# A change to a kernel

A Trainium2 kernel in raw Bass. Each change is traced through the code before it is run; then its result is given, and at the end why.

## The inputs

The reference program's inputs, by name, type and shape:

~~~text
L0_attn_x: float32 [2, 1024, 512]
L0_attn_Wq: float32 [512, 512]
L0_attn_bq: float32 [512]
L0_attn_Wk: float32 [512, 512]
L0_attn_bk: float32 [512]
L0_attn_Wv: float32 [512, 512]
L0_attn_bv: float32 [512]
L0_attn_Wo: float32 [512, 512]
L0_attn_bo: float32 [512]
L0_ffn_gate_w: float32 [1792, 512]
L0_ffn_gate_su: float32 [1792, 4]
L0_ffn_gate_sv: float32 [4, 512]
L0_ffn_up_w: float32 [1792, 512]
L0_ffn_up_su: float32 [1792, 4]
L0_ffn_up_sv: float32 [4, 512]
L0_ffn_down_w: float32 [512, 1792]
L0_ffn_down_su: float32 [512, 4]
L0_ffn_down_sv: float32 [4, 1792]
L1_attn_in_proj_w: float32 [10304, 512]
L1_attn_conv_weight: float32 [6144, 4]
L1_attn_conv_bias: float32 [6144]
L1_attn_dt_bias: float32 [64]
L1_attn_A_log: float32 [64]
L1_attn_D: float32 [64]
L1_attn_norm_weight: float32 [4096]
L1_attn_out_proj_w: float32 [512, 4096]
L1_ffn_w_gate_up: float32 [2752, 512]
L1_ffn_w_down: float32 [512, 1376]
~~~

## The kernel

This version passes the check below. Parts that the changes do not touch are left out, as marked.

~~~python
from contextlib import ExitStack
import concourse.bass as bass
from concourse import mybir
ALU = mybir.AluOpType
ACT = mybir.ActivationFunctionType
AX = mybir.AxisListType
F32 = mybir.dt.float32
F32R = mybir.dt.float32r
BF16 = mybir.dt.bfloat16
B, L, D = 2, 1024, 512
P = 128
TT = L // P
KT = D // P
HALF = 512
EPS = 1e-5
NEG = -1e30
AH, HD = 32, 16
QUAD = 4
NQ = AH // QUAD
# ... lines 20 to 26 left out
MH, MP, MN, MG, MK = 64, 64, 128, 8, 4
# ... lines 28 to 32 left out
CPH = HALF // P
# ... lines 34 to 41 left out
def build(nc, x, w_attn, qk_bias, bv, bo, w_ffn0, lr0, lr0_const, w_ffn1,
          w_mamba, w_dt, conv_par, dt_bias, a_log, d_skip, out):
    ctx = ExitStack()
    with ctx:
        def sb(name, shape, dt=F32, stack=ctx):
            return stack.enter_context(nc.sbuf_tensor(name, shape, dt))
        def sem(name):
            return ctx.enter_context(nc.semaphore(name))
        banks = ctx.enter_context(nc.psum_tensor("banks", [P, 8, HALF], F32))
        bank = [banks[:, i, :] for i in range(8)]
        X = sb("X", [P, TT, D])
# ... lines 53 to 58 left out
        after = sb("after", [P, P])
        after_r = sb("after_r", [P, P], F32R)
        quarter = sb("quarter", [P, P])
        half_neg = sb("half_neg", [P, TT])
        stats = sb("stats", [P, 2, TT, 6])
        mv = sb("mv", [P, 2, TT, 2])
        var_eps = sb("var_eps", [P, 2, TT])
        neg_mean = sb("neg_mean", [P, 2, TT])
        rstd = sb("rstd", [P, 2, TT])
        shift = sb("shift", [P, 2, TT])
        with ExitStack() as s:
            sb("under_xn", [P, XN_AT], stack=s)
            xn = sb("xn", [P, 2, D], stack=s)
        with ExitStack() as s:
            sb("under_x_next", [P, TT * AH * VW], stack=s)
            x_next = sb("x_next", [P, TT, D], stack=s)
        with ExitStack() as s:
            V = sb("V", [P, TT, AH, VW], stack=s)
            with ExitStack() as s2:
                stack_q = [sb("stack_q0", [P, QUAD, L], F32R, stack=s2)]
# ... lines 79 to 92 stand in the diff
                mt_hi = sb("mt_hi", [QUAD * TT, P], F32R, stack=s2)
                mt_lo = sb("mt_lo", [QUAD * TT, P], F32R, stack=s2)
                rsum = sb("rsum", [P, CPH, QUAD], stack=s2)
                with ExitStack() as s3:
                    wv_raw = sb("wv_raw", [P, KT, D], stack=s3)
                    wv_hi = sb("wv_hi", [P, KT, D], F32R, stack=s3)
                    wv_lo = sb("wv_lo", [P, KT, D], F32R, stack=s3)
                    bv_sb = sb("bv_sb", [P, D], stack=s3)
                with ExitStack() as s3:
                    stack_q.append(sb("stack_q1", [P, QUAD, L], F32R, stack=s3))
                    stack_k.append(sb("stack_k1", [P, QUAD, L], F32R, stack=s3))
        with ExitStack() as s:
            sb("under_values", [P, TT, AH, VW], stack=s)
            wo_raw = sb("wo_raw", [P, KT, D], stack=s)
            wo_hi = sb("wo_hi", [P, KT, D], F32R, stack=s)
            wo_lo = sb("wo_lo", [P, KT, D], F32R, stack=s)
            bo_sb = sb("bo_sb", [P, D], stack=s)
        with ExitStack() as s:
# ... lines 111 to 118 left out
            sg = sb("sg", [P, 2, HALF], stack=s)
            hf = sb("hf", [P, 2, HALF], stack=s)
            h_hi = [sb(f"h_hi{i}", [P, L], F32R, stack=s) for i in range(2)]
            h_lo = [sb(f"h_lo{i}", [P, L], F32R, stack=s) for i in range(2)]
        with ExitStack() as s:
# ... lines 124 to 126 left out
            with ExitStack() as s2:
# ... lines 128 to 137 left out
                xbc = [sb(f"xbc{i}", [P, CT, HALF], stack=s2) for i in range(2)]
                carry = sb("carry", [P, CT, MK - 1], stack=s2)
                conv = [sb(f"conv{i}", [P, HALF], stack=s2) for i in range(2)]
# ... lines 141 to 165 left out
                ss = sb("ss", [P, 1], stack=s2)
                rg = sb("rg", [P, 1], stack=s2)
                yn = sb("yn", [P, GI], stack=s2)
                yt_hi = sb("yt_hi", [P, XT, P], F32R, stack=s2)
                yt_lo = sb("yt_lo", [P, XT, P], F32R, stack=s2)
        consts_ready = sem("consts_ready")
        phase_end = sem("phase_end")
        held_waits = sem("held_waits")
        x_in = [sem("x_in0"), sem("x_in1")]
        x_kept = [sem("x_kept0"), sem("x_kept1")]
        out_done = [sem("out_done0"), sem("out_done1")]
        var_ready, rstd_ready = [sem("post_var"), sem("pre_var")], [sem("post_rstd"), sem("pre_rstd")]
        y_normed, x_added = sem("y_normed"), sem("x_added")
        xn_ready, xt_done, xt_hi, xt_free = (sem(n) for n in ("xn_ready", "xt_done", "xt_hi", "xt_free"))
        wv_in, wv_ready, v_used = sem("wv_in"), sem("wv_ready"), sem("v_used")
        wo_in, wo_ready, at_done, at_hi, at_free, o_done, o_free = (
            sem(n) for n in ("wo_in", "wo_ready", "at_done", "at_hi", "at_free", "o_done", "o_free"))
# ... lines 183 to 189 stand in the diff
        st_done = [sem("st_done0"), sem("st_done1")]
        exp_done = [sem("exp_done0"), sem("exp_done1")]
        masked = [sem("masked0"), sem("masked1")]
        pv_done, ot_ready, o_zero = sem("pv_done"), sem("ot_ready"), sem("o_zero")
        F = [{n: sem(f"{n}_{i}") for n in (
            "raw_in0", "raw_in1", "lr_const", "lr_zero", "lr_ready", "lr_done", "weff", "w_ready", "g_done", "u_done", "sg_done",
            "hf_done", "hi_done", "h_ready", "dn_done", "dn_used")}
            for i in range(2)]
        dt_turned_mm, dt_turned_ready = sem("dt_turned_mm"), sem("dt_turned_ready")
        dt_w_in, dt_w_ready, dt_mm, dt_sum, dt_soft, dt_a, dt_cs, dt_exp = (
            sem(n) for n in ("dt_w_in", "dt_w_ready", "dt_mm", "dt_sum", "dt_soft", "dt_a", "dt_cs", "dt_exp"))
        m_raw_in = [sem("m_raw_in0"), sem("m_raw_in1")]
        m_hi, m_split, cpar_in = sem("m_hi"), sem("m_split"), sem("cpar_in")
        gt_ready, m_zero = sem("gt_ready"), sem("m_zero")
        proj_done, gate_done = sem("proj_done"), sem("gate_done")
        pre_ready, conv_ready, cth_ready, xbc_ready = (
            sem(n) for n in ("pre_ready", "conv_ready", "cth_ready", "xbc_ready"))
        gate_th, gate_used = sem("gate_th"), sem("gate_used")
        xtr_done, x_tm_ready = sem("xtr_done"), sem("x_tm_ready")
        bc_done, bc_ready = sem("bc_done"), sem("bc_ready")
        au_ready, d_done, decay_ready, m_ready = (sem(n) for n in ("au_ready", "d_done", "decay_ready", "m_ready"))
        pool_x = sem("pool_x")
        inter_done, inter_used, intra_done, y_ready = (
            sem(n) for n in ("inter_done", "inter_used", "intra_done", "y_ready"))
        ss_ready, rg_ready, yn_ready = sem("ss_ready"), sem("rg_ready"), sem("yn_ready")
        yt_done, yt_hi_ready, yt_ready, mo_done, mo_used = (
            sem(n) for n in ("yt_done", "yt_hi_ready", "yt_ready", "mo_done", "mo_used"))
        st_mm, state_ready, state_dec = sem("st_mm"), sem("state_ready"), sem("state_dec")
# ... lines 218 to 221 left out
        def held(eng, semaphore, value):
            eng.wait_ge(semaphore, value)
            eng.sem_inc(held_waits, 1)
        def leave(eng, b, phase):
            eng.drain().then_inc(phase_end, 1)
        def enter(eng, b, phase):
            held(eng, phase_end, START + b * (5 * PHASES) + 5 * phase)
        STEPS = [(s, (j,)) for s in range(2) for j in range(CPH * (s + 1))]
        PIECES = [(h, i, s, min((i + 1) * P - s * HALF, HALF), s == i // CPH)
                  for h in range(QUAD) for i in range(TT) for s in range(i // CPH + 1)]
        NS, NP = len(STEPS), len(PIECES)
        def blocks(n):
            s, keys = STEPS[n]
            at, out = 0, []
            for j in keys:
                lo = max(j * P - s * HALF, 0)
                out.append((j, lo, at, HALF - lo))
                at += HALF - lo
            return out
# ... lines 241 to 249 stand in the diff
                for _ in range(count):
                    if pieces:
                        yield "piece", *pieces.pop(0)
            def project(f, use):
                yield "proj", f, use, 0
                yield "proj", f, use, 1
                yield "proj_hi", f, use
# ... lines 257 to 283 stand in the diff
                        yield "score", t, n, q
                        turning = n == NS - 2 and q < 2 and t + 1 < NQ
                        if n == NS - 2 and q == 1 and t + 1 < NQ:
                            yield "maxima", t + 1
                            yield "maxima_out", t + 1
                        yield from some(0 if turning else 2 if n in (2, 3) and q == 0 else 1)
                    if n > 0:
                        yield "values", t, n - 1
                    if n == 1 and t > 0:
                        yield "turn", t - 1, 1
                        yield "turn_out", t - 1, 1
# ... lines 295 to 302 stand in the diff
        ORDER = list(attention_order())
        RING_USES = [o for o in ORDER if o[0] in ("piece", "values_in", "maxima", "turn") or o[0] == "proj" and o[3] == 0]
        RING_ENDS = [o[:3] for o in ORDER if o[0] in ("piece", "values_in", "maxima", "turn") or o[0] == "proj" and o[3]]
        RING = len(RING_ENDS)
        FREED = {"piece": "piece", "values_in": "values_out", "turn": "turn_out"}
        FREES = [o for o in ORDER if o[0] in FREED.values()]
        FREE = len(FREES)
        def release(use):
            kind, *arg = use
            if kind == "proj":
                return "part_lo_ready", 4 * arg[0] + arg[1] + 1, ORDER.index(("proj_lo", *arg[:2]))
            if kind == "maxima":
                return "mt_ready", arg[0] + 1, ORDER.index(("maxima_out", *arg))
            end = (FREED[kind], *arg)
            return "ring_free", FREES.index(end) + 1, ORDER.index(end)
        def ring_banks():
            last, bank_of, before = {}, {}, {}
            for use in RING_USES:
                started_at = ORDER.index(use)
# ... lines 322 to 324 left out
                bank_of[use[:3]], before[use[:3]] = k, last.get(k)
                last[k] = release(use)
# ... lines 327 to 329 left out
        RING_BANK, BEFORE, FIRST_SCORES = ring_banks()
        FREE_COUNTS = {"part_lo_ready": (part_lo_ready, 16), "mt_ready": (mt_ready, NQ), "ring_free": (ring_free, FREE)}
# ... lines 332 to 343 left out
        def m_uses(last):
            uses = []
            for c in range(TT):
                s = c // CPH
                if not (last and s == 1):
                    uses += [("proj", s * CT + ft) for ft in PROJ_AT[c % CPH]]
                uses.append(("gate", c))
            return uses
        @block.sync
        def _(sp):
            sp.wait_ge(consts_ready, 1)
            def x_half(row, h):
                return x[row].rearrange("(t p) d -> p t d", p=P)[:, h * CPH:(h + 1) * CPH, :]
            for h in range(2):
                sp.dma_start(x_next[:, h * CPH:(h + 1) * CPH, :], x_half(0, h)).then_inc(x_in[h], 16)
            with sp.Fori(0, B) as b:
                enter(sp, b, ATT)
                def load_qk(f):
                    if f > 0:
                        held(sp, wqk_ready, b * 8 + 2 * f)
                    if f > 1:
                        held(sp, part_lo_ready, b * 16 + 4 * (f - 1))
                    sp.dma_start(wqk_raw[:], w_attn[KT + 2 * f:KT + 2 * f + 2].rearrange("n p c -> p n c")
                                 ).then_inc(wqk_in, 16)
                    sp.dma_start(qk_b[:, f % 2, :], qk_bias[f]).then_inc(wqk_in, 16)
                def stack(t):
                    f, par = t // 2, t % 2
                    held(sp, part_hi_ready, b * 16 + 4 * f + 4)
                    held(sp, part_lo_ready, b * 16 + 4 * f + 4)
                    if t >= 4:
                        held(sp, pv_done, b * (NQ * NS) + (t - 3) * NS)
                    for h in range(QUAD):
                        src = slice(HD * (QUAD * par + h), HD * (QUAD * par + h + 1))
                        for dst, which, parts in ((stack_q[f % 2], 0, (part_hi, part_hi, part_lo)),
                                                  (stack_k[f % 2], 1, (part_hi, part_lo, part_hi))):
# ... lines 379 to 385 stand in the diff
                        at = 64 * (t % 2) + ROWS + r
                        sp.dma_start(stack_q[t // 2 % 2][at:at + 1, :, :].bitcast(F32),
                                     part[:].bitcast(F32)).then_inc(mt_in, 16)
                def ones_in(buf):
                    for row in (ROWS, ROWS + 1, 64 + ROWS, 64 + ROWS + 1):
                        sp.dma_start(stack_k[buf][row:row + 1, :, :].bitcast(F32), ones[0:QUAD * TT, :]
                                     ).then_inc(ones_rows, 16)
                load_qk(0)
                sp.dma_start(wv_raw[:], w_attn[0:KT].rearrange("n p c -> p n c")).then_inc(wv_in, 16)
                sp.dma_start(bv_sb[:], bv).then_inc(wv_in, 16)
# ... lines 396 to 421 stand in the diff
                def ffn_loads(i, w, n, lowrank):
                    f = F[i]
                    def load(p, par, first=False, split=None):
                        t = p * 2 + par
                        if not first:
                            held(sp, f["w_ready"], (b * n + t) * 3 - 3 if split is None else b * n * 3 + split)
                        sp.dma_start(f_raw[par][:], w[t].rearrange("m p c -> p m c")).then_inc(f[f"raw_in{par}"], 16)
                        if lowrank:
                            for at in STACK_AT:
                                sp.dma_start(lr_raw[par][at:at + RANK, :], lr0[t]).then_inc(f[f"raw_in{par}"], 16)
                    load(0, 0, True)
                    load(0, 1, True)
                    if i == 1:
                        for h in range(2):
                            sp.dma_start(x_next[:, h * CPH:(h + 1) * CPH, :], x_half(B - 1, h)).then_inc(x_in[h], 16)
                    for par in range(2):
                        load(1, par, split=w_place(par, 2) + 1)
# ... lines 439 to 449 left out
                for dst, src in ((wdt_raw[:], w_dt), (dtb[:], dt_bias), (alog[:], a_log), (dsk[:], d_skip)):
                    sp.dma_start(dst, src).then_inc(dt_w_in, 16)
                leave(sp, b, STEPS_DT)
                def m_load(g, at, use, first=False):
                    if not first:
                        held(sp, m_split, b * (MG * W_PER_G) + use - 1)
# ... lines 456 to 479 left out
        def _(pe):
            pe.wait_ge(consts_ready, 1)
            def three(dst, a_hi, a_lo, w_hi, w_lo, kt, first, last):
                pe.matmul(dst, a_hi(kt), w_hi(kt), start=first, stop=False)
                pe.matmul(dst, a_lo(kt), w_hi(kt), start=False, stop=False)
                return pe.matmul(dst, a_hi(kt), w_lo(kt), start=False, stop=last)
            def tokens(dst, i, w_hi, w_lo, cols=None):
# ... lines 487 to 491 left out
            def features(dst, w_hi, w_lo, s):
                tok = slice(s * HALF, (s + 1) * HALF)
# ... lines 494 to 497 left out
            def norm_turn(e, e_in_row, tiles):
                for i in tiles:
                    src = xn_of(e_in_row, i // CPH)
# ... lines 501 to 503 left out
                    for k in range(KT):
                        r = pe.transpose(bank[4 + i % 2][:, k * P:(k + 1) * P], src[:, i % 2, k * P:(k + 1) * P],
# ... lines 506 to 509 left out
            def factor(b, n, p, par, m, first=False):
# ... lines 511 to 515 left out
                if not (first and m < 2):
# ... lines 517 to 632 left out
            with pe.Fori(0, B) as b:
# ... lines 634 to 636 left out
                def bank_free(freed):
                    if freed is not None:
                        semaphore, per_row = FREE_COUNTS[freed[0]]
                        pe.wait_ge(semaphore, b * per_row + freed[1])
                for what, *arg in ORDER:
                    use = (what, *arg[:2])
                    if what == "proj":
                        f, use_f, part = arg
                        which, tok = use_f // 2, slice(use_f % 2 * HALF, (use_f % 2 + 1) * HALF)
                        if use_f == 0 and part == 0:
                            pe.wait_ge(wqk_ready, b * 8 + 2 * f + 2)
                        if part == 0:
                            bank_free(BEFORE[use])
                        for kt in (2 * part, 2 * part + 1):
                            r = three(bank[RING_BANK[use]][:], lambda k: wqk_hi[:, which, k * P:(k + 1) * P],
                                      lambda k: wqk_lo[:, which, k * P:(k + 1) * P],
                                      lambda k: xhi[:, k, tok], lambda k: xlo[:, k, tok], kt, kt == 0, kt == KT - 1)
                        if part:
                            r.then_inc(ring_done, 1)
                    elif what == "values_in":
                        i, = arg
                        if i == 0:
                            pe.wait_ge(wv_ready, b + 1)
                        bank_free(BEFORE[use])
                        tokens(bank[RING_BANK[use]][:], i, wv_hi, wv_lo).then_inc(ring_done, 1)
                    elif what == "piece":
                        t, n = arg
# ... lines 664 to 670 stand in the diff
                                  start=True, stop=True).then_inc(ring_done, 1)
                    elif what == "maxima":
                        t, = arg
                        pe.wait_ge(mx_ready, b * NQ + t + 1)
                        bank_free(BEFORE[use])
                        pe.transpose(bank[RING_BANK[use]][0:QUAD * TT, 0:P], mx[:, 0, :], ident[:]
                                     ).then_inc(ring_done, 1)
                    elif what == "score":
                        t, n, h = arg
                        s = STEPS[n][0]
                        base, buf = 64 * (t % 2), t // 2 % 2
                        it = b * (NQ * NS) + (t * NS + n)
                        if n == 0 and h == 0 and t % 2 == 0 and t < 4:
                            pe.wait_ge(ones_rows, b * (16 * 8) + 16 * 4 * (t // 2 + 1))
                        if n == 0 and h == 0:
                            pe.wait_ge(mt_in, START + (b * NQ + t + 1) * 32)
                        if n == 0 and t == 0:
# ... lines 688 to 690 left out
                        for j, lo, at, w in blocks(n):
                            r = pe.matmul(bank[h][:, at:at + w],
                                          stack_k[buf][base:base + ROWS + 2, h, j * P:(j + 1) * P],
                                          stack_q[buf][base:base + ROWS + 2, h, s * HALF + lo:(s + 1) * HALF],
# ... lines 695 to 697 left out
                    elif what == "values":
                        t, n = arg
                        s, keys = STEPS[n]
                        it = b * (NQ * NS) + (t * NS + n)
                        if keys[0] == 0:
                            pe.wait_ge(ot_ready, START + b * (2 * NQ) + 2 * t + s)
                        for p in range(2):
                            if keys[-1] * P >= s * HALF:
                                pe.wait_ge(masked[p], b * (NQ * TT) + (t * TT + keys[-1] + 1))
                            else:
                                pe.wait_ge(exp_done[p], START + it + 1)
                        for j, lo, at, w in blocks(n):
                            for h in range(QUAD):
                                r = pe.matmul(bank[6][32 * h:32 * h + VW, lo:HALF], V[:, j, QUAD * t + h, :],
                                              probs[n % 2][:, h, at:at + w], start=j == 0,
# ... lines 713 to 715 left out
                    elif what == "turn":
                        t, s = arg
                        pe.wait_ge(ot_ready, START + b * (2 * NQ) + 2 * t + s + 1)
                        bank_free(BEFORE[use])
                        for k in range(CPH):
                            r = pe.transpose(bank[RING_BANK[use]][:, k * P:(k + 1) * P], ot[:, k * P:(k + 1) * P], ident[:])
# ... lines 722 to 749 left out
                def steps_in(s):
                    tok = slice(s * HALF, (s + 1) * HALF)
# ... lines 752 to 765 left out
                def project(g, s, ft):
                    pe.wait_ge(m_split, b * (MG * W_PER_G) + g * W_PER_G + (ft + 1))
                    features(bank[ft % 2][:], wx_hi[:, ft, :], wx_lo[:, ft, :], s).then_inc(proj_done, 1)
                def bank_read(g, at, uses):
# ... lines 770 to 774 left out
                    if kind == "proj":
# ... lines 776 to 798 left out
                def m_group(g, first, last):
                    uses = m_uses(last)
                    at = 0
                    for c in range(TT):
                        it = (b * MG + g) * TT + c
                        s, ck = c // CPH, slice(c % CPH * P, (c % CPH + 1) * P)
                        start = first and c == 0
# ... lines 806 to 820 left out
                        while uses[at][0] == "proj":
# ... lines 822 to 869 left out
                for ft in range(CT):
# ... lines 871 to 874 left out
                    project(0, 0, ft)
# ... lines 876 to 900 left out
        def _(act):
            act.wait_ge(consts_ready, 1)
            def turned(src):
                return src.rearrange("p (k t) -> p k t", t=P)
# ... lines 905 to 910 left out
            def normed_x(e, e_in_row, tiles):
                src = x_next if e_in_row == 0 else X
                last = tiles[0]
                for i in (*tiles, None):
                    if i is not None:
# ... lines 916 to 920 left out
                        act.activation(dst[:, i % 2, :], src[:, i, :], ACT.Identity, scale=rstd[:, PRE, i:i + 1],
# ... lines 922 to 926 left out
            def ffn(b, i, n):
# ... lines 928 to 932 left out
                def hidden_hi(t, par, s, middle=False):
# ... lines 934 to 937 left out
                    act.copy(h_hi[par][:, s * HALF:(s + 1) * HALF], hf[:, s, :]).then_inc(f["hi_done"], 1)
# ... lines 939 to 966 left out
                    gated(d, 1)
                    hidden_hi(d, d % 2, 1)
                else:
                    e = b * 4 + 4
                    normed_x(e, 0, (0, 1))
                    gated(c, 1)
                    hidden_hi(c, c % 2, 1)
                    normed_x(e, 0, (2, 3))
                    gated(d, 1)
                    hidden_hi(d, d % 2, 1)
                    normed_x(e, 0, half(1))
            normed_x(0, 0, range(TT))
            with act.Fori(0, B) as b:
                enter(act, b, ATT)
                for what, *arg in ORDER:
                    if what == "proj_hi":
                        f, use = arg
# ... lines 984 to 998 stand in the diff
                        w = sum(width for _, _, _, width in blocks(n))
# ... lines 1000 to 1005 stand in the diff
                leave(act, b, ATT)
                enter(act, b, PROJ)
                for i in range(TT):
                    act.wait_ge(at_done, b * TT + i + 1)
                    act.copy(xhi[:, :, i * P:(i + 1) * P], turned(bank[2 + i % 2])).then_inc(at_hi, 1)
                leave(act, b, PROJ)
                normed_y(b * 4 + 0, half(0))
                normed_x(b * 4 + 1, 1, half(0))
                ffn(b, 0, NF0)
                leave(act, b, FFN0)
                normed_x(b * 4 + 2, 2, half(0))
                enter(act, b, STEPS_DT)
                def split_hi(dst, n, g):
                    act.wait_ge(m_raw_in[n % 2], (b * (MG * W_PER_G // 2) + g * (W_PER_G // 2) + n // 2) * 16 + 16)
                    raw = m_raw[:, n % 2, :]
                    if n >= CT + KT:
                        col = CT * (MK + 1) + (n - CT - KT)
# ... lines 1023 to 1025 left out
                def before_conv(src, pi, n, s, first=False):
                    ft, par = n % CT, n % 2
                    act.wait_ge(proj_done, pi + 1)
                    if not first:
                        act.wait_ge(xbc_ready, pi - 1)
                    if not s:
                        act.copy(carry[:, ft, :], src[:, HALF - MK + 1:HALF])
                    o = ft * (MK + 1)
                    act.activation(conv[par][:], src, ACT.Identity, scale=cpar[:, o + MK - 1:o + MK],
# ... lines 1035 to 1047 left out
                def m_group(g, first, last):
# ... lines 1049 to 1058 left out
                    for c in range(TT):
                        it = (b * MG + g) * TT + c
                        start = first and c == 0
# ... lines 1062 to 1070 left out
                        while uses[at][0] == "proj":
# ... lines 1072 to 1096 left out
                        for h in range(HPG):
                            own = slice(h * MP, (h + 1) * MP)
                            r = act.activation(yv[:, own], bank[6][:, own], ACT.Identity, scale=gt[:, EC, c, h:h + 1])
# ... lines 1100 to 1168 left out
                for h in range(2):
                    act.wait_ge(x_added, START + ((b * 4 + 3) * TT + (h + 1) * CPH))
                    own = slice(h * CPH, (h + 1) * CPH)
                    act.dma_start(out[b].rearrange("(t p) d -> p t d", p=P)[:, own, :], X[:, own, :]
                                  ).then_inc(out_done[h], 16)
        @block.vector
        def _(dve):
            dve.wait_ge(consts_ready, 1)
            def stats_of(kind, src, i):
                dve.bn_stats(stats[:, kind, i, :], src[:, i, :])
            def moments(kind, h):
                own = slice(h * CPH, (h + 1) * CPH)
# ... lines 1181 to 1184 left out
                dve.tensor_scalar(neg_mean[:, kind, own], mv[:, kind, own, 0], -1.0, None, ALU.mult)
                dve.tensor_scalar(var_eps[:, kind, own], mv[:, kind, own, 1], EPS, None, ALU.add)
                dve.drain().then_inc(var_ready[kind], 1)
            def moments_y(h, tiles=None):
                dve.drain()
                for i in half(h) if tiles is None else tiles:
                    stats_of(POST, Y, i)
                moments(POST, h)
            def moments_x(e, h):
                for i in half(h):
                    dve.wait_ge(x_added, START + (e * TT + i + 1))
                    stats_of(PRE, X, i)
# ... lines 1197 to 1202 left out
            def add_y(e, tiles):
                for i in tiles:
                    dve.wait_ge(y_normed, e * TT + i + 1)
                    dve.tensor_tensor(X[:, i, :], X[:, i, :], Y[:, i, :], ALU.add).then_inc(x_added, 1)
# ... lines 1207 to 1212 left out
            def ffn(b, i, n, lowrank):
# ... lines 1214 to 1220 left out
                def hidden_lo(t, par, s, middle=False):
                    it = b * n * 2 + (t * 2 + s if middle else g_place(n, t, s))
                    dve.wait_ge(f["hi_done"], it + 1)
                    cols = slice(s * HALF, (s + 1) * HALF)
                    dve.tensor_tensor(h_lo[par][:, cols], hf[:, s, :], h_hi[par][:, cols].bitcast(F32),
# ... lines 1226 to 1249 left out
                if i == 0:
                    dve.wait_ge(x_kept[1], b * 16 + 16)
# ... lines 1252 to 1313 left out
                    norm_lo(e, (4,))
                    gather(d, 4)
                    norm_lo(e, (5,))
                    gather(d, 6)
            for h in range(2):
                dve.wait_ge(x_in[h], 16)
                for i in half(h):
                    stats_of(PRE, x_next, i)
                moments(PRE, h)
            norm_lo(0, range(TT))
            with dve.Fori(0, B) as b:
                enter(dve, b, ATT)
                dve.memset(bank[6], 0.0).then_inc(o_zero, 1)
                dve.memset(V[:, :, :, HD:VW], 1.0)
                held(dve, mask_built, b + 1)
                for what, *arg in ORDER:
                    if what == "proj_lo":
# ... lines 1331 to 1339 stand in the diff
                        if i == 0:
                            dve.wait_ge(wv_in, b * 32 + 32)
                        dve.wait_ge(ring_done, b * RING + RING_ENDS.index(("values_in", i)) + 1)
                        dve.tensor_tensor(V[:, i, :, 0:HD], bank[RING_BANK["values_in", i]].rearrange("p (h d) -> p h d", d=HD),
                                          bv_sb[:].rearrange("p (h d) -> p h d", d=HD), ALU.add
                                          ).then_inc(ring_free, 1)
                        if i == TT - 1:
                            dve.drain().then_inc(v_used, 1)
                    elif what == "piece":
                        t, n = arg
                        h, i, s, cols, diag = PIECES[n]
                        src, col = bank[RING_BANK["piece", t, n]][:, 0:cols], mx[:, s, h * TT + i:h * TT + i + 1]
                        done = b * RING + RING_ENDS.index(("piece", t, n)) + 1
                        if diag:
                            held(dve, ring_done, done)
                            dve.tensor_tensor_reduce(out=src, in0=src, in1=mask_qk[:, HALF - cols:HALF], scale=1.0,
                                                     scalar=NEG, op0=ALU.add, op1=ALU.max, accum_out=col
                                                     ).then_inc(ring_free, 1)
                        else:
                            dve.wait_ge(ring_done, done)
                            dve.tensor_reduce(col, src, AX.X, ALU.max).then_inc(ring_free, 1)
                    elif what == "maxima":
# ... lines 1362 to 1365 left out
                    elif what == "maxima_out":
                        t, = arg
                        dve.wait_ge(ring_done, b * RING + RING_ENDS.index(("maxima", t)) + 1)
                        dve.wait_ge(mt_in, START + (b * NQ + t) * 32)
                        src = bank[RING_BANK["maxima", t]][0:QUAD * TT, 0:P]
                        dve.tensor_scalar(mt_hi[:], src, -1.0, None, ALU.mult)
                        dve.drain()
                        dve.scalar_tensor_tensor(out=mt_lo[:], in0=src, scalar=-1.0, in1=mt_hi[:].bitcast(F32),
                                                 op0=ALU.mult, op1=ALU.subtract
                                                 ).then_inc(mt_ready, 1)
                    elif what == "values":
                        t, n = arg
                        s, keys = STEPS[n]
                        if keys[-1] == CPH * (s + 1) - 1:
                            dve.wait_ge(pv_done, b * (NQ * NS) + (t * NS + n) + 1)
                            dve.tensor_copy(ot[:], bank[6]).then_inc(ot_ready, 1)
                    elif what == "turn_out":
                        t, s = arg
                        dve.wait_ge(ring_done, b * RING + RING_ENDS.index(("turn", t, s)) + 1)
                        o = bank[RING_BANK["turn", t, s]].rearrange("p (k h r) -> p k h r", k=CPH, h=QUAD)
                        dve.reciprocal(rsum[:], o[:, :, :, HD])
                        dve.drain()
                        cols = slice(t * QUAD * HD, (t + 1) * QUAD * HD)
                        dst = Y[:, s * CPH:(s + 1) * CPH, cols].rearrange("p k (h d) -> p k h d", d=HD)
                        dve.tensor_tensor(dst, o[:, :, :, 0:HD],
                                          rsum[:].unsqueeze(3).broadcast_to([P, CPH, QUAD, HD]), ALU.mult
# ... lines 1392 to 1425 left out
                def convolve(src, pi, n, s):
                    ft, par = n % CT, n % 2
                    dve.wait_ge(pre_ready, pi + 1)
                    for k in range(MK - 1):
# ... lines 1430 to 1434 left out
                        rest = conv[par][:, lag:HALF]
                        r = dve.scalar_tensor_tensor(out=rest, in0=src[:, 0:HALF - lag], scalar=cpar[:, o:o + 1],
# ... lines 1437 to 1456 left out
                def gather(it, c, first=False):
                    dve.wait_ge(mo_done, START + it + 1)
                    if first:
# ... lines 1460 to 1470 left out
                def m_group(g, first, last):
# ... lines 1472 to 1477 left out
                    for c in range(TT):
                        it = (b * MG + g) * TT + c
                        start = first and c == 0
# ... lines 1481 to 1483 left out
                        while uses[at][0] == "proj":
# ... lines 1485 to 1515 left out
                        if not start:
                            gather(it - 1, (c - 1) % TT, first)
# ... lines 1518 to 1529 left out
                def steps_copy(s):
                    dve.wait_ge(dt_turned_mm, b * 2 + s + 1)
                    dve.tensor_copy(dt_turned[:, s * HALF:(s + 1) * HALF], bank[6 + s][0:MH, :]
# ... lines 1533 to 1595 left out
        def _(pool):
# ... lines 1597 to 1601 left out
            def select(m, src, op, p_step, x_step, fill):
                pool.affine_select(out=m[:], in_=src[:], compare_op=op, fill=fill, base=0,
# ... lines 1604 to 1617 left out
            def root(kind, e, h):
                own = slice(h * CPH, (h + 1) * CPH)
                pool.wait_ge(var_ready[kind], e * 2 + h + 1)
                pool.tensor_tensor(rstd[:, kind, own], var_eps[:, kind, own], half_neg[:, 0:CPH], ALU.pow)
                pool.drain()
                pool.tensor_tensor(shift[:, kind, own], neg_mean[:, kind, own], rstd[:, kind, own], ALU.mult
                                   ).then_inc(rstd_ready[kind], 1)
            def add_y(e, tiles):
                for i in tiles:
                    pool.wait_ge(y_normed, e * TT + i + 1)
                    pool.tensor_tensor(X[:, i, :], X[:, i, :], Y[:, i, :], ALU.add).then_inc(x_added, 1)
# ... lines 1629 to 1650 left out
            def ffn(b, i, n, lowrank):
# ... lines 1652 to 1659 left out
                def split_tile(p, par, read=None):
                    t = p * 2 + par
                    for m in range(3):
                        if m == 0:
                            held(pool, f["u_done"], b * n * 2 + (t * 2 - 2 if read is None else read))
# ... lines 1665 to 1699 left out
            with pool.Fori(0, B) as b:
# ... lines 1701 to 1703 left out
                pool.affine_select(out=mask_qk[:, HALF - P:HALF], in_=mask_qk[:, HALF - P:HALF],
                                   compare_op=ALU.is_ge, fill=NEG, base=0, pattern=[[-1, P]],
                                   channel_multiplier=1).then_inc(mask_built, 1)
                for what, *arg in ORDER:
                    if what == "proj" and arg[1:] == [0, 0]:
                        f = arg[0]
                        held(pool, wqk_in, (b * (NQ // 2) + f + 1) * 32)
                        if f > 0:
                            held(pool, ring_done, b * RING + RING_ENDS.index(("proj", f - 1, 3)) + 1)
                        split(wqk_hi[:], wqk_lo[:], wqk_raw[:]).then_inc(wqk_ready, 2)
                    elif what == "values_in" and arg == [0]:
                        held(pool, wv_in, b * 32 + 32)
                        split(wv_hi[:], wv_lo[:], wv_raw[:]).then_inc(wv_ready, 1)
                    elif what == "score" and arg[2] % 2:
                        t, n, p = arg[0], arg[1], arg[2] // 2
                        for j, lo, at, w in blocks(n):
                            if j * P < STEPS[n][0] * HALF:
                                continue
                            if at == 0:
                                held(pool, exp_done[p], START + b * (NQ * NS) + (t * NS + n) + 1)
                            own = probs[n % 2][:, 2 * p:2 * p + 2, at:at + P]
                            pool.affine_select(out=own, in_=own, compare_op=ALU.is_ge, fill=0.0, base=0,
                                               pattern=[[0, 2], [1, P]], channel_multiplier=-1
                                               ).then_inc(masked[p], 1)
                        if (t, n, p) == (NQ - 1, NS // 2, 0):
# ... lines 1729 to 1735 left out
                pool.wait_ge(x_kept[0], b * 16 + 16)
# ... lines 1737 to 1760 left out
                def m_group(g, first, last):
                    sm = (b * MG + g) * (TT - 1)
                    for c in range(TT):
# ... lines 1764 to 1776 left out
                        if c == 0 and not first:
# ... lines 1778 to 1835 left out
def kernel(**inputs):
    import numpy as np
    import concourse.bacc as bacc
    from concourse.bass_utils import run_bass_kernel_spmd as run
# ... lines 1840 to 1868 left out
    proj = a["L1_attn_in_proj_w"]
# ... lines 1870 to 1873 left out
    xbc_w = channels(proj[inner:2 * inner + 2 * gn])
    arrays["w_mamba"] = np.concatenate([
        by_out(xbc_w.reshape(-1, D)).reshape(MG, CT, P, D),
        proj[:inner].reshape(MG, GI, KT, P).transpose(0, 2, 3, 1),
        a["L1_attn_out_proj_w"].T.reshape(MG, XT, P, D)], 1)
    arrays["w_dt"] = proj[-MH:].T.reshape(KT, P, MH).transpose(1, 0, 2)
# ... lines 1880 to 1895 left out
~~~

## The check

Each version is built for the chip and then run in the instruction-level simulator with its race detector on. The run must end, and the outputs must be finite and agree with the reference within bounds. A version can fail by a data race, a semaphore race, a deadlock, NaN or inf, wrong values, a read of memory that it has not written, or a refusal by the build. The simulator fills memory that was never written with NaN and refuses most reads of bytes that still belong to an earlier tile.

## Change 1, to the kernel above

~~~diff
--- before.py
+++ after.py
@@ -79,14 +79,16 @@
                 stack_k = [sb("stack_k0", [P, QUAD, L], F32R, stack=s2)]
                 part_hi = [sb("part_hi", [P, 2, L], F32R, stack=s2)[:]]
                 part_lo = [sb("part_lo", [P, 2, L], F32R, stack=s2)[:]]
-                for part, h in ((part_hi, 0), (part_lo, 1)):
-                    own = X[:, h * CPH:(h + 1) * CPH, :].rearrange("p (w u) d -> p w (u d)", w=2)
-                    part.append(own.bitcast(F32R))
                 wqk_raw = sb("wqk_raw", [P, 2, D], stack=s2)
                 wqk_hi = sb("wqk_hi", [P, 2, D], F32R, stack=s2)
                 wqk_lo = sb("wqk_lo", [P, 2, D], F32R, stack=s2)
                 qk_b = sb("qk_b", [P, 2, 2], stack=s2)
                 probs = [sb(f"probs{i}", [P, QUAD, HALF], stack=s2) for i in range(2)]
+                for part, h in ((part_hi, 0), (part_lo, 1)):
+                    part.append(probs[h][:].rearrange("p (w u) d -> p w (u d)", w=2).bitcast(F32R))
+                    part.append(part[0])
+                    own = X[:, h * CPH:(h + 1) * CPH, :].rearrange("p (w u) d -> p w (u d)", w=2)
+                    part.append(own.bitcast(F32R))
                 ot = sb("ot", [P, HALF], stack=s2)
                 mask_qk = sb("mask_qk", [P, HALF], stack=s2)
                 mx = sb("mx", [P, 2, QUAD * TT], stack=s2)
@@ -183,7 +185,7 @@
         wqk_in, wqk_ready, wqk_used = sem("wqk_in"), sem("wqk_ready"), sem("wqk_used")
         ring_done, ring_free = sem("ring_done"), sem("ring_free")
         part_hi_ready, part_lo_ready = sem("part_hi_ready"), sem("part_lo_ready")
-        stacked = [[sem(f"stacked{par}_{h}") for h in range(QUAD)] for par in range(2)]
+        stacked = [[[sem(f"stacked{buf}_{par}_{h}") for h in range(QUAD)] for par in range(2)] for buf in range(2)]
         ones_rows = sem("ones_rows")
         mx_ready, mask_built = sem("mx_ready"), sem("mask_built")
         mt_ready, mt_in = sem("mt_ready"), sem("mt_in")
@@ -241,9 +243,7 @@
         STACKED = 16 * 6
         AHEAD = 6
         MAIN_BANKS, FIRST_BANKS = (4, 5, 7), (4, 5, 7, 0, 1, 2, 3)
-        PROJ_STEPS = {(0, 1): (1, 2), (0, 3): (1, 3)}
-        for t, f in ((1, 2), (3, 3)):
-            PROJ_STEPS.update({(t, 2 * use + 1): (f, use) for use in range(4)})
+        PER_BLOCK = 4
         def attention_order():
             pieces = [(t, n) for t in range(NQ) for n in range(NP)]
             def some(count):
@@ -257,27 +257,30 @@
                 yield "proj_lo", f, use
             for use in range(4):
                 yield from project(0, use)
-            for i in range(2):
+            for i in range(3):
                 yield "values_in", i
                 yield "values_out", i
-            for n in range(NP):
-                if n % 6 == 3 and n < 36:
-                    yield "values_in", 2 + n // 6
-                if n % 6 == 2 and 2 < n < 42:
-                    yield "values_out", 1 + n // 6
-                if n in (36, 40, 43, 46):
-                    yield "proj", 1, int(n > 40), int(n in (40, 46))
-                if n in (40, 46):
-                    yield "proj_hi", 1, int(n > 40)
-                if n == 45:
-                    yield "proj_lo", 1, 0
-                yield from some(1)
-            yield "maxima", 0
-            yield from some(2)
-            yield "maxima_out", 0
-            yield from some(2)
-            yield "proj_lo", 1, 1
-            yield from some(AHEAD - 4)
+            blocks_left = [("values", 3), (1, 0), ("values", 4), (1, 1), ("values", 5), (1, 2), ("values", 6), (1, 3),
+                           ("values", 7), (2, 0), (2, 1), (2, 2), (2, 3), None, (3, 0), (3, 1), (3, 2), (3, 3)]
+            for block_ in blocks_left:
+                if block_ is None:
+                    yield "maxima", 0
+                    yield from some(2)
+                    yield "maxima_out", 0
+                    yield from some(AHEAD - 2)
+                    continue
+                first, second = block_
+                values = first == "values"
+                if values:
+                    yield "values_in", second
+                else:
+                    yield "proj", first, second, 0
+                    yield "proj", first, second, 1
+                    yield "proj_hi", first, second
+                count = min(PER_BLOCK, len(pieces) - (NQ - 1) * NP) if len(pieces) > (NQ - 1) * NP else 0
+                yield from some(min(count, 2))
+                yield ("values_out", second) if values else ("proj_lo", first, second)
+                yield from some(count - min(count, 2))
             for t in range(NQ):
                 for n in range(NS):
                     for q in range(QUAD):
@@ -295,8 +298,6 @@
                     if n == 7:
                         yield "turn", t, 0
                         yield "turn_out", t, 0
-                    if (t, n) in PROJ_STEPS:
-                        yield from project(*PROJ_STEPS[t, n])
                 yield "values", t, NS - 1
             yield "turn", NQ - 1, 1
             yield "turn_out", NQ - 1, 1
@@ -379,7 +380,7 @@
                             for r, part in enumerate(parts):
                                 at = 64 * par + HD * r
                                 sp.dma_start(dst[at:at + HD, h, :].bitcast(F32),
-                                             part[f % 2][src, which, :].bitcast(F32)).then_inc(stacked[par][h], 16)
+                                             part[f][src, which, :].bitcast(F32)).then_inc(stacked[f % 2][par][h], 16)
                 def put_maxima(t):
                     held(sp, mt_ready, b * NQ + t + 1)
                     for r, part in ((0, mt_hi), (1, mt_lo)):
@@ -396,26 +397,27 @@
                 ones_in(0)
                 load_qk(1)
                 stack(0)
+                load_qk(2)
                 stack(1)
-                put_maxima(0)
-                load_qk(2)
+                load_qk(3)
                 held(sp, v_used, b + 1)
                 ones_in(1)
                 stack(2)
-                put_maxima(1)
-                load_qk(3)
-                for t in range(2, NQ):
-                    if t + 1 < NQ:
-                        stack(t + 1)
+                stack(3)
+                put_maxima(0)
+                for t in range(1, NQ):
                     put_maxima(t)
+                    if t + 3 < NQ:
+                        stack(t + 3)
+                    if t + 3 == NQ - 1:
+                        for par in range(2):
+                            for h in range(QUAD):
+                                held(sp, stacked[1][par][h], (b + 1) * (2 * STACKED))
+                        for h in range(2):
+                            sp.dma_start(X[:, h * CPH:(h + 1) * CPH, :], x_half(b, h)).then_inc(x_kept[h], 16)
                 held(sp, pv_done, b * (NQ * NS) + (NQ - 2) * NS)
                 sp.dma_start(wo_raw[:], w_attn[3 * KT:4 * KT].rearrange("n p c -> p n c")).then_inc(wo_in, 16)
                 sp.dma_start(bo_sb[:], bo).then_inc(wo_in, 16)
-                for par in range(2):
-                    for h in range(QUAD):
-                        held(sp, stacked[par][h], (b + 1) * (NQ // 2 * STACKED))
-                for h in range(2):
-                    sp.dma_start(X[:, h * CPH:(h + 1) * CPH, :], x_half(b, h)).then_inc(x_kept[h], 16)
                 leave(sp, b, ATT)
                 enter(sp, b, PROJ)
                 leave(sp, b, PROJ)
@@ -664,7 +666,7 @@
                         h, i, s, cols, _ = PIECES[n]
                         base, buf = 64 * (t % 2), t // 2 % 2
                         if i == 0:
-                            pe.wait_ge(stacked[t % 2][h], (b * (NQ // 2) + t // 2 + 1) * STACKED)
+                            pe.wait_ge(stacked[t // 2 % 2][t % 2][h], (b * 2 + t // 4 + 1) * STACKED)
                         bank_free(BEFORE[use])
                         pe.matmul(bank[RING_BANK[use]][:, 0:cols], stack_q[buf][base:base + ROWS, h, i * P:(i + 1) * P],
                                   stack_k[buf][base:base + ROWS, h, s * HALF:s * HALF + cols],
@@ -984,15 +986,15 @@
                         which, s = use // 2, use % 2
                         if use == 0:
                             act.wait_ge(wqk_in, (b * (NQ // 2) + f + 1) * 32)
-                        if use == 0 and f > 1:
+                        if use == 0 and f == 2:
                             for par in range(2):
                                 for h in range(QUAD):
-                                    act.wait_ge(stacked[par][h], (b * (NQ // 2) + f - 1) * STACKED)
-                        if use == 0 and f == 1:
+                                    act.wait_ge(stacked[0][par][h], (b * 2 + 1) * STACKED)
+                        if use == 0 and f == 3:
                             for h in range(2):
                                 act.wait_ge(out_done[h], START + b * 16)
                         act.wait_ge(ring_done, b * RING + RING_ENDS.index(("proj", f, use)) + 1)
-                        act.activation(part_hi[f % 2][:, which, s * HALF:(s + 1) * HALF], bank[RING_BANK["proj", f, use]],
+                        act.activation(part_hi[f][:, which, s * HALF:(s + 1) * HALF], bank[RING_BANK["proj", f, use]],
                                        ACT.Identity, bias=qk_b[:, f % 2, which:which + 1]).then_inc(part_hi_ready, 1)
                     elif what == "score" and arg[2] % 2:
                         t, n, p = arg[0], arg[1], arg[2] // 2
@@ -1000,6 +1002,10 @@
                         it = b * (NQ * NS) + (t * NS + n)
                         if p == 0 and (t > 0 or n >= 2):
                             act.wait_ge(pv_done, it - 1)
+                        if t == 0 and n < 2 and p == 0:
+                            for par in range(2):
+                                for h in range(QUAD):
+                                    act.wait_ge(stacked[1][par][h], (b * 2 + 1) * STACKED)
                         act.wait_ge(st_done[p], it + 1)
                         act.activation(probs[n % 2][:, 2 * p:2 * p + 2, 0:w], banks[:, 2 * p:2 * p + 2, 0:w],
                                        ACT.Exp, scale=1.0 / HD ** 0.5).then_inc(exp_done[p], 1)
@@ -1331,9 +1337,9 @@
                         f, use = arg
                         which, cols = use // 2, slice(use % 2 * HALF, (use % 2 + 1) * HALF)
                         dve.wait_ge(part_hi_ready, b * 16 + 4 * f + use + 1)
-                        dve.scalar_tensor_tensor(out=part_lo[f % 2][:, which, cols], in0=bank[RING_BANK["proj", f, use]],
+                        dve.scalar_tensor_tensor(out=part_lo[f][:, which, cols], in0=bank[RING_BANK["proj", f, use]],
                                                  scalar=qk_b[:, f % 2, which:which + 1],
-                                                 in1=part_hi[f % 2][:, which, cols].bitcast(F32),
+                                                 in1=part_hi[f][:, which, cols].bitcast(F32),
                                                  op0=ALU.add, op1=ALU.subtract).then_inc(part_lo_ready, 1)
                     elif what == "values_out":
                         i, = arg
~~~

### Trace

1. The hunks in order.
- Views: `part_hi` becomes [own, `probs[0]`, own again, X half 0]. `part_lo` becomes [own, `probs[1]`, own again, X half 1].
- `stacked` gains a buffer index, for 16 semaphores where there were 8.
- `PROJ_STEPS` goes and `PER_BLOCK = 4` comes in. `attention_order` puts all projections before the first score and drops those inside the t loop.
- `stack(t)` reads `part[f]` and increments `stacked[f % 2][par][h]`.
- The sync queue is reordered: loads and stacks run earlier, and the X DMA moves to t = 4.
- PE's piece wait is reindexed.
- ACT's f == 2 and f == 3 waits change, and a new wait precedes the first exps.
- DVE's `proj_lo` indexes `part_lo[f]` and `part_hi[f]`.

2. Views. `probs[h]` is [128, 4, 512]. With w=2 it becomes [128, 2, 1024], the shape of `part_hi[0]` and the expression already used for X. Each view holds 2048 four-byte elements per partition. The operands are SBUF for ACT, DVE and DMA, all legal, and the start partitions are unchanged. `probs` is now allocated before the loop that names it. No allocation grows. The printed semaphores come to 139, plus 8 = 147, below the 256 on the core, of which some are reserved.

3. Order. `PIECES` has 4 heads × (4·1 + 4·2) = 48 entries. The condition `len(pieces) > (NQ - 1) * NP` limits blocks to tile 0. From ("values", 3), twelve blocks take 4 each and reach 48 at (2, 2). Block (2, 3) gets count 0. `None` then yields maxima 0, 2 pieces, maxima_out 0 and 4 pieces, which makes 6 pieces of tile 1. The old text also gave 2+2+2 = 6. Blocks (3, *) find 330 pieces left, not above 336, so count is 0. The main loop takes 48 − 2 + 2 = 48 per tile, so the lead stays 6. `values_in` runs 0..7 once each, and the projections run (0..3, 0..3) in order, so `4 * arg[0] + arg[1] + 1` still equals the `part_lo_ready` count.

4. Does a piece of tile 1 overwrite `mx` under the maxima transpose? PE issues that piece after the transpose, PE matmuls complete in program order, and DVE waits for the piece's `ring_done`. Closed.

5. Ring banks. Proj (3, 3) may hold one of banks 0..3 until `proj_lo`, just before the first score. `release` covers "proj" and gives `part_lo_ready` 16. The pick in `ring_banks` and the waits behind `FIRST_SCORES` are left out. The printed parts are computed from `ORDER`, and at most a few uses are open at once among seven banks.

6. Sync queue, row 0. `load_qk(1)` needs `wqk_ready` 2. `stack(0)` needs part hi and lo at 4. `load_qk(2)` needs `wqk_ready` 4, pool's split for f=1, which needs load 1 and proj (0, 3). `stack(1)` needs 4. `load_qk(3)` needs `wqk_ready` 6 and `part_lo_ready` 8. The split for f=2 needs `wqk_in` 96 from `load_qk(2)` and the end of proj (1, 3). PE reaches (1, 3) through pieces of tile 0, which need `stack(0)`, already issued. Next comes `v_used` (values_out 7 precedes (2, 0)), then `ones_in(1)` and stacks 2 and 3, which need counts 8. `put_maxima(0)` needs `mt_ready` 1. No edge points forward.

7. f = 3 on that queue: the split needs `wqk_in` 128 from `load_qk(3)`, and ACT's f == 2 wait needs stacks 0 and 1, both issued earlier. Does `load_qk(3)` overwrite a live `qk_b[1]`? It holds for `part_lo_ready` 8, after the last f=1 reader. `wqk_raw` is protected by `wqk_ready` 6. ACT's wait for 96 may be executed late, but `load_qk(3)` starts only after pool has seen 96, so load 3 cannot stand in for a missing load 2.

8. Later trips. t=1: `put_maxima(1)`, then `stack(4)` with `pv_done` 12, tile 0 finished. t=2: stack 5 at 24. t=4: stack 7 at 48, tiles 0..3 finished. Pieces of tile 7 are first issued during tile 5 or 6, so the stack is not waiting on its own consumers. `put_maxima(5)` comes after the wait for stack 7's DMAs, which depend on nothing later. No deadlock.

9. Counts. `stacked[1][par][h]` receives f=1 and f=3, six DMAs of 16 each, so 192 per row. PE waits: t=0 gives (2b+1)·96 on buffer 0, t=4 gives (2b+2)·96, t=2 and t=6 likewise on buffer 1. The X wait is (b+1)·192, the full count. Can stack 6 satisfy a wait meant for stack 2? Stack 6 needs `pv_done` 36, and PE has taken stack 2's wait by then. ACT's new wait precedes the exps of tile 0, hence those values. Closed.

10. Buffer reuse, own part: f=2 overwrites f=0. ACT waits 96 on all eight `stacked[0]`, which covers reads of both hi and lo. DVE's lo write follows ACT through `part_hi_ready`. Stacks 4 and 5 read f=2, and no later projection writes that part before the next row's `enter`.

11. Buffer reuse, probs. f=1 hi is in `probs[0]` and lo in `probs[1]`, read by stacks 2 and 3. The first exp writes `probs[0]` at n=0 and `probs[1]` at n=1. ACT first waits `stacked[1][par][h]` at (b·2+1)·96. Its p=1 writes come later in the same queue. Pool masks only after `exp_done`, and PE reads after both. In row 1, f=1 writes follow `enter(act, 1, ATT)`, after the earlier value matmuls.

12. Buffer reuse, X. f=3 writes X after `out_done`, which covers the previous output's read. The old f == 1 wait moved with its first X writer. DVE's X write follows `part_hi_ready`. The X DMA follows both writers through stack 6's holds and all readers through the 192 counts. `x_kept` consumers still wait at b·16+16.

13. Aliases. `stack_q1` and `stack_k1` cover `wv_*`. Stacks 2 and 3 are behind `v_used`, which follows all values matmuls and V additions. `wo_raw` still waits for tiles 0..5 and lies over buffer 0, last used by tile 5.

14. `ones_rows`: can the PE wait for 64 at tile 0 be met by `ones_in(1)`? That set is now issued after `v_used`, well before the first score, instead of after `put_maxima(0)`. The Trainium skill's DMA page says that DMAs on one queue need not complete in order, so 64 does not name the first set strictly. The old order also put no `ones_rows` wait between the sets: `put_maxima(0)` waited only `mt_ready`. The logical looseness is not new, but the window is wider in time. In practice the first four small DMAs precede `stack(0)` and all of tile 0's pieces, so they land long before the second set. This stays open as a detector risk.

15. Weighing. No certain fault was met. The riskiest new access is the exp write into `probs[0]` and `probs[1]` over f=1's parts, closed by `act.wait_ge(stacked[1][par][h], (b * 2 + 1) * STACKED)`. What remains is the `ones_rows` count (a semaphore race if strictly judged) and the unseen bank selection. The forecast is a pass.

Verdict before the run: it passes the check (chance of passing: 77 in 100).

### Result

The version passed the check. It also gave the right result on a Trainium2 chip.

## Why change 1 passed

A near version failed with a semaphore race:

~~~text
SemaphoreRace: SP (I-200) increments semaphore 140:stacked1_0 from 96 to 112 and is not ordered after Activation (I-9477)'s wait for it >= 96, which can be met by SP (I-126) (incremented it to 16), SP (I-127) (incremented it to 32), SP (I-128) (incremented it to 48), SP (I-129) (incremented it to 64), SP (I-130) (incremented it to 80), SP (I-131) (incremented it to 96) and also by SP (I-127) (incremented it to 32), SP (I-128) (incremented it to 48), SP (I-129) (incremented it to 64), SP (I-130) (incremented it to 80), SP (I-131) (incremented it to 96) and this update: on hardware the wait may pass after either.
~~~

From that version to this one:

~~~diff
--- before.py
+++ after.py
@@ -186,5 +186,5 @@
         ring_done, ring_free = sem("ring_done"), sem("ring_free")
         part_hi_ready, part_lo_ready = sem("part_hi_ready"), sem("part_lo_ready")
-        stacked = [[sem(f"stacked{par}_{h}") for h in range(QUAD)] for par in range(2)]
+        stacked = [[[sem(f"stacked{buf}_{par}_{h}") for h in range(QUAD)] for par in range(2)] for buf in range(2)]
         ones_rows = sem("ones_rows")
         mx_ready, mask_built = sem("mx_ready"), sem("mask_built")
@@ -381,5 +381,5 @@
                                 at = 64 * par + HD * r
                                 sp.dma_start(dst[at:at + HD, h, :].bitcast(F32),
-                                             part[f][src, which, :].bitcast(F32)).then_inc(stacked[par][h], 16)
+                                             part[f][src, which, :].bitcast(F32)).then_inc(stacked[f % 2][par][h], 16)
                 def put_maxima(t):
                     held(sp, mt_ready, b * NQ + t + 1)
@@ -413,5 +413,5 @@
                         for par in range(2):
                             for h in range(QUAD):
-                                held(sp, stacked[par][h], (b + 1) * (NQ // 2 * STACKED))
+                                held(sp, stacked[1][par][h], (b + 1) * (2 * STACKED))
                         for h in range(2):
                             sp.dma_start(X[:, h * CPH:(h + 1) * CPH, :], x_half(b, h)).then_inc(x_kept[h], 16)
@@ -667,5 +667,5 @@
                         base, buf = 64 * (t % 2), t // 2 % 2
                         if i == 0:
-                            pe.wait_ge(stacked[t % 2][h], (b * (NQ // 2) + t // 2 + 1) * STACKED)
+                            pe.wait_ge(stacked[t // 2 % 2][t % 2][h], (b * 2 + t // 4 + 1) * STACKED)
                         bank_free(BEFORE[use])
                         pe.matmul(bank[RING_BANK[use]][:, 0:cols], stack_q[buf][base:base + ROWS, h, i * P:(i + 1) * P],
@@ -990,5 +990,5 @@
                             for par in range(2):
                                 for h in range(QUAD):
-                                    act.wait_ge(stacked[par][h], (b * (NQ // 2) + 1) * STACKED)
+                                    act.wait_ge(stacked[0][par][h], (b * 2 + 1) * STACKED)
                         if use == 0 and f == 3:
                             for h in range(2):
@@ -1006,5 +1006,5 @@
                             for par in range(2):
                                 for h in range(QUAD):
-                                    act.wait_ge(stacked[par][h], (b * (NQ // 2) + 2) * STACKED)
+                                    act.wait_ge(stacked[1][par][h], (b * 2 + 1) * STACKED)
                         act.wait_ge(st_done[p], it + 1)
                         act.activation(probs[n % 2][:, 2 * p:2 * p + 2, 0:w], banks[:, 2 * p:2 * p + 2, 0:w],
~~~

The weakest place is ACT's `f == 2` wait for stack(0) and stack(1), because SP now issues stack(2) and stack(3) before `put_maxima(0)`.

In the near version stack(1) and stack(3) both raised `stacked[1][0]`. SP had learned from no wait that stack(1)'s six DMAs had landed, so I-200's increment from 96 to 112 could stand in for I-126's and meet I-9477's wait for 96. That wait is the `f == 2` one: ACT's only other printed wait on these semaphores asks for 192 in row 0.

`stacked[f % 2][par][h]` separates them. `stacked[0]` next rises at stack(4) and stack(5), which hold `pv_done` 12 and 24. Those counts follow tile 0's exps, queued on ACT after its `f == 2` wait. `stacked[1]` next rises at stack(6) and stack(7), held at 36 and 48, after ACT's new wait and PE's waits.

The original kernel shared one semaphore safely. `put_maxima(0)` preceded stack(2) and `put_maxima(1)` preceded stack(3). `mt_ready` 1 and 2 come after PE's `stacked` waits for tiles 0 and 1, so all six increments had already landed.

The rule is in the message: an increment that a wait does not count, and that could stand in for one it counts, must be ordered after that wait or after the increments that the wait counts. The Trainium skill's DMA page supports it: completion is not FIFO per issuing engine.

The trace in hindsight. The forecast was right. Step 9 decided most: 192 per row on `stacked[1]`, and stack(6) held at `pv_done` 36. It never set ACT's `f == 2` wait against the next raise of `stacked[0]`, the pair the near version broke; stack(4) and stack(5) at 12 and 24 close it.

Step 2's 139 plus 8 recounts to 147. The message's id 140 for the 41st semaphore suggests numbering from 100, so ids would likely end at 246, still inside 256.

Step 14's `ones_rows` doubt is settled for the checker. On the chip side `v_used` likely implies stack(0)'s first head landed. Step 5 rested on left-out bank code; the pass settles it.

To carry over. When DMA stacks are issued earlier and share a counting semaphore, check for every waiter that the next group's increments come after that wait or after the increments it counts are known to have landed; otherwise give each buffer its own semaphore.
